# A change to a kernel

A Trainium2 kernel in raw Bass. Each change is traced through the code before it is run; then its result is given, and at the end why.

## The inputs

The reference program's inputs, by name, type and shape:

~~~text
x: float32 [8, 128, 512]
itok_B_0_7: int32 [8]
itok_B_2_6: int32 [8]
itok_B_0_23: int32 [8]
itok_Bx16_0_63: int32 [8, 16]
itok_B_207_1644: int32 [8]
L0_cond_W: float32 [512, 512]
L0_cond_Wr: float32 [8, 512]
L0_cond_A: float32 [8, 16, 512]
L0_cond_B: float32 [8, 512, 16]
L1_cond_W_gate: float32 [1376, 512]
L1_cond_W_up: float32 [1376, 512]
L1_cond_W_down: float32 [512, 1376]
L1_cond_A_gate: float32 [1, 16, 16, 512]
L1_cond_B_gate: float32 [1, 16, 1376, 16]
L1_cond_A_up: float32 [1, 16, 16, 512]
L1_cond_B_up: float32 [1, 16, 1376, 16]
L1_cond_A_down: float32 [1, 16, 16, 1376]
L1_cond_B_down: float32 [1, 16, 512, 16]
L2_cond_W: float32 [512, 512]
L2_cond_b: float32 [512]
L2_cond_lora_As: float32 [32, 512, 16]
L2_cond_lora_Bs: float32 [32, 16, 512]
L3_cond_Wq: float32 [4096, 512]
L3_cond_Wk: float32 [1024, 512]
L3_cond_Wv: float32 [1024, 512]
L3_cond_Wo: float32 [512, 4096]
L3_cond_q_norm_w: float32 [128]
L3_cond_k_norm_w: float32 [128]
L3_cond_k_cache: float32 [64, 32, 8, 128]
L3_cond_v_cache: float32 [64, 32, 8, 128]
~~~

## The kernel

This version passes the check below. Parts that the changes do not touch are left out, as marked.

~~~python
import concourse.bass as bass
from concourse import mybir
from contextlib import ExitStack
import numpy as np
P = 128
NB, T, D = 8, 128, 512
NT = NB * T
C = D // P
HALF = 512
E, R = 8, 16
F = 1376
FC = (F + P - 1) // P
FR = F - (FC - 1) * P
FG = F // R
HQ, HK, DH = 32, 8, 128
REP = HQ // HK
PAGES, PSIZE, NPP = 64, 32, 16
L = NPP * PSIZE
KC = L // P
KEYS = L + T
NGP = HK // 2
UNITS = 2 * NB
EPS = 1e-6
SCALE = 1.0 / float(np.sqrt(DH))
NEG = -1e30
TWO_PI = 2.0 * np.pi
ROUND = 1.5 * 2.0 ** 23
# ... lines 28 to 30 left out
K_ID, K_BM, K_IO, K_E, K_FR, K_P, K_END = 0, 128, 136, 648, 656, 720, 721
def constants():
    k = np.zeros((P, K_END), np.float32)
    k[:, K_ID:K_BM] = np.eye(P)
    k[:, K_BM:K_IO] = np.arange(P)[:, None] // R == np.arange(NB)[None]
    k[:, K_IO:K_E] = np.arange(L)[None]
    k[:, K_E:K_FR] = np.arange(E)[None]
    k[:, K_FR:K_P] = (np.float32(1.0) / np.power(np.float32(10000.0), np.arange(0, DH, 2, dtype=np.float32) / np.float32(DH)))[None]
    k[:, K_P] = np.arange(P)
    return k
fp32, i32, u32 = mybir.dt.float32, mybir.dt.int32, mybir.dt.uint32
ALU = mybir.AluOpType
ACT = mybir.ActivationFunctionType
AX = mybir.AxisListType
def build(nc, a, out):
    with ExitStack() as ctx:
        def sb(name, shape, dt=fp32):
            return ctx.enter_context(nc.sbuf_tensor(name, shape, dt))
        const = sb("const", [P, K_END])
        xT = sb("xT", [P, C, NT])
        ints = sb("ints", [P, 2, NB], i32)
        q_w = sb("q_w", [P, DH])
        k_w = sb("k_w", [P, DH])
        banks = ctx.enter_context(nc.psum_tensor("banks", [P, 8, 512], fp32))
        layers012(nc, a, const, xT, ints, q_w, k_w, banks)
        attention(nc, a, out, const, xT, ints, q_w, k_w, banks)
def layers012(nc, a, const, xT_b, ints, q_w, k_w, banks):
    ident = const[:, K_ID:K_BM]
    blockmask = const[:, K_BM:K_IO]
    def bank(n):
        return banks[:, n, :]
    with ExitStack() as part1:
        ctx = part1
        def sb(name, shape, dt=fp32, stack=ctx):
            return stack.enter_context(nc.sbuf_tensor(name, shape, dt))
        def sem(name):
            return ctx.enter_context(nc.semaphore(name))
        xT_a = sb("xT_a", [P, C, NT], stack=part1)
        RAW = 8
# ... lines 70 to 121 left out
        def rows(src, n, m=P):
            return src[n * P:n * P + m, :]
        def blockwise(dst, n, m=P):
            return dst[:, :, n * P:n * P + m]
# ... lines 126 to 145 left out
        def fr(n):
            return P if n < FC - 1 else FR
# ... lines 148 to 200 left out
        AD_TAIL = [g for g, (k, n) in enumerate(groups) if k == "ad" and 4 * n + 4 > FC - 1][0]
        GATHERED = 16 * (6 * NB + 2 * NB)
        block = ctx.enter_context(nc.Block())
        @block.sync
        def _(sp):
            sp.dma_start(const[:, :], a["shape_constants"]).then_inc(consts_in, 16)
            for k, g in sorted(ring_groups.items()):
                if k >= RAW:
                    prev = ring_groups[k - RAW]
                    sp.wait_ge(tr_filled[prev % 2], prev // 2 + 1)
                dst, src = load_of(g)
                sp.dma_start(dst, src).then_inc(raw_in[k % RAW], 16)
        @block.gpsimd
        def _(pool):
# ... lines 215 to 220 left out
            for b in range(NB):
                k = pool.value_load(idx[0:1, b:b + 1], min_val=0, max_val=15)
                rb = slice(R * b, R * b + R)
                def row(name):
                    return a[name][0][bass.ds(k, 1)].rearrange("o r d -> (o r) d")
                pool.dma_start(ag_raw[rb, :], row("L1_cond_A_gate")).then_inc(gath_in, 16)
                pool.dma_start(au_raw[rb, :], row("L1_cond_A_up")).then_inc(gath_in, 16)
# ... lines 228 to 236 left out
            for b in range(NB):
                k = pool.value_load(idx2[0:1, b:b + 1], min_val=0, max_val=31)
                pool.dma_start(a2T[:, :, R * b:R * b + R], a["L2_cond_lora_As"][bass.ds(k, 1)].rearrange("o (c p) r -> p (o c) r", p=P)).then_inc(gath_in, 16)
                pool.dma_start(b2R[R * b:R * b + R, :], a["L2_cond_lora_Bs"][bass.ds(k, 1)].rearrange("o r d -> (o r) d")).then_inc(gath_in, 16)
            pool.wait_ge(gath_in, GATHERED)
            pool.tensor_copy(bd_sorted, bd_raw.rearrange("p b s r -> p s b r"))
# ... lines 243 to 264 left out
            def all_copied(g):
                pe.wait_ge(tr_evac[0], (g + 1) // 2)
                pe.wait_ge(tr_evac[1], g // 2)
            def linear(wT, blocks, lhs_rank, x_of, rank_of, half):
                for n in range(C):
                    k = done["lin"]
                    if k >= 2:
                        pe.wait_ge(lin_evac, k - 1)
                    dst = bank(6 + k % 2)
                    for c, m in enumerate(blocks):
                        pe.matmul(dst, wT[0:m, c, n * P:(n + 1) * P], x_of(c, m, half), start=(c == 0), stop=False)
                    pe.matmul(dst, lhs_rank[:, n * P:(n + 1) * P], rank_of(half), start=False, stop=True).then_inc(lin_filled, 1)
                    done["lin"] += 1
            def rank_products(pairs, x, half):
                for n, w in enumerate(pairs):
                    for c in range(C):
                        last = pe.matmul(bank(2 + n), w[:, c, :], x[:, c, half * HALF:(half + 1) * HALF], start=(c == 0), stop=(c == C - 1))
                last.then_inc(rank_filled, 1)
# ... lines 283 to 337 left out
        def copy_out(eng, g):
            _, dst, src = transposes_of(g)
            eng.wait_ge(tr_filled[g % 2], g // 2 + 1)
            f = nc.scalar.copy if g % 2 == 0 else nc.vector.tensor_copy
            if g == AD_TAIL:
                f(dst, src)
                n = FC - 1
                dst, src = adT[0:FR, n, :], banks[0:FR, g % 2, (n % 4) * P:(n % 4 + 1) * P]
            f(dst, src).then_inc(tr_evac[g % 2], 1)
# ... lines 347 to 366 left out
            def link(ins):
                steps[0] += 1
                ins.then_inc(dve_step, 1)
                dve.wait_ge(dve_step, steps[0])
# ... lines 371 to 375 left out
            def per_tile(col):
                return col.to_broadcast([P, NB, E])
            link(nc.vector.tensor_tensor(rt[:, 1, :, :], e_index, per_tile(rt[:, 5, :, 0:1]), ALU.is_equal))
            dve.wait_ge(router_in, 1)
            link(nc.vector.scalar_tensor_tensor(logit[:, :, :], rt[:, 1, :, :], 5.0,
                                                bank(4)[:, 0:NB * E].rearrange("p (t e) -> p t e", t=NB), ALU.mult, ALU.add))
            for t in range(NB):
                last = nc.vector.max(top[:, t, :], logit[:, t, :])
            link(last)
            for t in range(NB):
                last = nc.vector.max_index(topi[:, t, :], top[:, t, :], logit[:, t, :])
            link(last)
            link(nc.vector.tensor_copy(rt[:, 5, :, 0:2], topi[:, :, 0:2]))
            nc.vector.tensor_tensor(rt[:, 0, :, 0], top[:, :, 1], top[:, :, 0], ALU.subtract).then_inc(router_d, 1)
            dve.wait_ge(router_exp, 1)
            link(nc.vector.tensor_scalar(rt[:, 0, :, 2], rt[:, 0, :, 1], 1.0, None, ALU.add))
            link(nc.vector.reciprocal(rt[:, 0, :, 3], rt[:, 0, :, 2]))
            link(nc.vector.tensor_tensor(rt[:, 0, :, 4], rt[:, 0, :, 1], rt[:, 0, :, 3], ALU.mult))
            for k in range(2):
                link(nc.vector.tensor_tensor(rt[:, 1 + k, :, :], e_index, per_tile(rt[:, 5, :, k:k + 1]), ALU.is_equal))
                link(nc.vector.tensor_tensor(rt[:, 3 + k, :, :], rt[:, 1 + k, :, :], per_tile(rt[:, 0, :, 3 + k:4 + k]), ALU.mult))
            link(nc.vector.tensor_tensor(rt[:, 1, :, :], rt[:, 3, :, :], rt[:, 4, :, :], ALU.add))
            nc.vector.tensor_copy(gate16.rearrange("p t e r -> p (t e) r"),
                                  rt[:, 1, :, :].rearrange("p t (e o) -> p (t e) o", o=1).to_broadcast([P, NB * E, R])).then_inc(gates_ready, 1)
            dve.wait_ge(rank_filled, 1)
            dve.wait_ge(gateT_evac, 1)
            nc.vector.tensor_tensor(rank_act[:, 0, 0:HALF], bank(2), xT_b[:, 0, 0:HALF], ALU.mult)
            nc.vector.tensor_tensor(rank_act[:, 0, HALF:], bank(3), xT_b[:, 0, HALF:], ALU.mult).then_inc(rank_evac, 1)
            for g in range(END0 + 1 - END0 % 2, END1, 2):
                copy_out(dve, g)
            def block_of(x, k):
                return x[:, k % C, (k // C % 2) * HALF:(k // C % 2 + 1) * HALF]
            def residual(k, dst, src):
                dve.wait_ge(lin_filled, k + 1)
                nc.vector.tensor_tensor(block_of(dst, k), bank(6 + k % 2), block_of(src, k), ALU.add).then_inc(lin_evac, 1)
            def own_rows(srcs, half, scale, n_rank):
                dve.wait_ge(rank_filled, n_rank)
                for k, src in enumerate(srcs):
                    for b in range(HALF // T):
                        t = half * HALF + b * T
                        last = nc.vector.tensor_scalar(rank_act[:, k, t:t + T], src[:, b * T:(b + 1) * T],
                                                       blockmask[:, t // T:t // T + 1], scale, ALU.mult, ALU.mult)
                last.then_inc(rank_evac, 1)
            for k in range(2 * C):
                residual(k, xT_b, xT_a)
            n_rank = 1
            n = 0
            for half in range(2):
                n_rank += 1
                own_rows([bank(2), bank(3)], half, 0.5, n_rank)
                for fc in range(FC):
                    m = fr(fc)
                    dve.wait_ge(silu_done, n + 1)
                    nc.vector.tensor_tensor(act_T[0:m, fc, :], silu[0:m, n % 2, :], bank(3 + 2 * (n % 2))[0:m, :], ALU.mult).then_inc(gu_evac, 1)
                    n += 1
                n_rank += 1
                own_rows([bank(2)], half, 0.5, n_rank)
                for k in range((2 + half) * C, (3 + half) * C):
                    residual(k, xT_a, xT_b)
            for half in range(2):
                n_rank += 1
                own_rows([bank(2)], half, 2.0, n_rank)
                for k in range((4 + half) * C, (5 + half) * C):
                    dve.wait_ge(lin_filled, k + 1)
                    nc.vector.scalar_tensor_tensor(block_of(xT_b, k), bank(6 + k % 2), bias2[:, k % C:k % C + 1], block_of(xT_a, k),
                                                   ALU.add, ALU.add).then_inc(lin_evac, 1)
def attention(nc, a, out, const, xT, ints, q_w, k_w, banks):
    ident = const[:, K_ID:K_BM]
    key_index = const[:, K_IO:K_E]
    def bank(n):
        return banks[:, n, :]
    QKV, OUT, SNEW = bank(0), bank(2), bank(5)
    flat01 = banks[:, 0:2, :].rearrange("p n c -> p (n c)")
    QK5 = flat01[:, 0:5 * DH].rearrange("p (h d) -> p h d", h=5)
    KV = bank(1)[:, 0:2 * DH]
    VN = bank(1)[:, DH:2 * DH]
    KTN = bank(1)[:, 2 * DH:3 * DH]
    with ExitStack() as ctx:
        def sb(name, shape, dt=fp32):
            return ctx.enter_context(nc.sbuf_tensor(name, shape, dt))
        acc = sb("acc", [P, NB, D])
        lens = sb("lens", [P, NB])
        pages = sb("pages", [1, NB * NPP], i32)
        tabs = sb("tabs", [P, NB, 4, DH])
        ang = sb("ang", [P, 4, NB * DH // 2])
        wq_raw = sb("wq_raw", [P, 8, D])
        wkv_raw = sb("wkv_raw", [P, 4, D])
        wo_raw = sb("wo_raw", [P, C, 2 * REP * DH])
        wqT = sb("wqT", [P, C, 2 * REP * DH])
        wkvT = sb("wkvT", [P, C, 2, 2 * DH])
        woT = sb("woT", [P, 2 * REP, D])
        xb = sb("xb", [P, C, T])
        tab = sb("tab", [P, 4, DH])
        len_b = sb("len_b", [P, 1])
        k_raw = sb("k_raw", [P, KC, 2, DH])
        v_raw = sb("v_raw", [P, KC, 2, DH])
        mask = sb("mask", [P, L])
        sq = sb("sq", [P, 5, DH])
        ss = sb("ss", [P, 3, 5])
        half_power = sb("half_power", [P, 5])
        qn = sb("qn", [P, 5, DH])
        rope_a = sb("rope_a", [P, 5, DH])
        rope_b = sb("rope_b", [P, 5, DH])
        qr = sb("qr", [P, 5, DH])
        qT = [sb(f"qT{s}", [P, REP, T]) for s in range(2)]
        kT = [sb(f"kT{s}", [P, KEYS]) for s in range(2)]
        v_new = [sb(f"v_new{s}", [P, DH]) for s in range(2)]
        probs = [sb(f"probs{s}", [P, REP, KEYS]) for s in range(2)]
        stat = sb("stat", [P, 2, 4, REP])
        sums = sb("sums", [P, 2, 4, REP])
        pT = [sb(f"pT{s}", [P, REP, T]) for s in range(2)]
        inv_rows = sb("inv_rows", [P, REP, DH])
        invT = sb("invT", [P, REP, T])
        oT = sb("oT", [P, REP, T])
        per_unit = {}
        def sem(name, n=0):
            s = ctx.enter_context(nc.semaphore(name))
            if n:
                per_unit[name] = (s, n)
            return s
        pages_in, tabs_ready, ang_ready, sin_ready = sem("pages_in"), sem("tabs_ready"), sem("ang_ready"), sem("sin_ready")
        x_filled, x_evac = [sem("x_filled0"), sem("x_filled1")], [sem("x_evac0"), sem("x_evac1")]
        w_in = sem("w_in")
        wt_filled, wt_evac = [sem("wt_filled0"), sem("wt_filled1")], [sem("wt_evac0"), sem("wt_evac1")]
        row_in, k_in, v_in = sem("row_in"), sem("k_in"), sem("v_in")
        step = sem("step")
        pstep = sem("pstep")
        out_stored = sem("out_stored")
        proj_filled = sem("proj_filled", 1)
        squared = sem("squared", 1)
        ms_ready = sem("ms_ready", 1)
        inv_rms = sem("inv_rms", 1)
        qn_ready = sem("qn_ready", 1)
        roped = sem("roped", 1)
        ktc_filled, ktc_evac = sem("ktc_filled", 1), sem("ktc_evac", 1)
        qt_filled, qt_evac = sem("qt_filled", 1), sem("qt_evac", 1)
        ktn_filled, ktn_evac = sem("ktn_filled", 1), sem("ktn_evac", 1)
        snew_filled = sem("snew_filled", 1)
        s_filled = sem("s_filled", REP)
        masked = sem("masked", REP)
        nmax_ready = sem("nmax_ready", REP)
        exp_done = sem("exp_done", REP)
        pt_filled = [sem(f"pt_filled{c}", 1) for c in range(KC + 1)]
        pt_evac = [sem(f"pt_evac{c}", 1) for c in range(KC + 1)]
        pv_done = sem("pv_done", KC + 1)
        inv_ready = sem("inv_ready", 1)
        inv_filled, inv_evac = sem("inv_filled", 1), sem("inv_evac", 1)
        o_ready = sem("o_ready", 1)
        out_filled, out_evac = sem("out_filled", 1), sem("out_evac", 1)
        newmax, total, summed = sem("newmax", 1), sem("total", 2), sem("summed", 1)
        mask_ready = sem("mask_ready")
        count = {s.name: n for s, n in per_unit.values()}
        def wait(eng, s, u, n=None):
            k = count[s.name]
            eng.wait_ge(s, (u + 2) * k + (k if n is None else n))
        def before_first(eng, sems):
            for s in sems:
                eng.sem_inc(s, 2 * count[s.name])
        def row_count(u, n):
            return (u + 2) * (n // 2)
        def loops(eng, prepare, front, scores, tail, both, last_both):
            with eng.Fori(0, NGP) as g:
                prepare(g)
                u0 = g * UNITS
                front(u0, 0, 0, True)
                scores(u0, 0, 0)
                front(u0 + 1, 1, 0, False)
                with eng.Fori(0, NB - 1) as b:
                    u = u0 + 2 * b
                    both(u + 1, 1, b)
                    both(u + 2, 0, b + 1)
                last_both(u0 + UNITS - 1, 1, NB - 1)
                tail(u0 + UNITS - 1, 1, NB - 1, True)
        def weights_place(n):
            if n < 8:
                return wqT[:, :, n * P:(n + 1) * P]
            if n < 12:
                j, k = (n - 8) % 2, (n - 8) // 2
                return wkvT[:, :, j, k * DH:(k + 1) * DH]
            return woT[:, (n % 2) * REP:(n % 2 + 1) * REP, (n - 12) // 2 * P:((n - 12) // 2 + 1) * P]
        def pt_slot_free(eng, u, c):
            wait(eng, pv_done, u - 1) if c < 2 else wait(eng, pv_done, u, c - 1)
        block = ctx.enter_context(nc.Block())
        @block.sync
        def _(sp):
            sp.dma_start(pages[:, :], a["itok_Bx16_0_63"].rearrange("(o b) n -> o (b n)", o=1)).then_inc(pages_in, 16)
            sp.wait_ge(pages_in, 16)
            sp.wait_ge(tabs_ready, 2)
            wq = a["L3_cond_Wq"].rearrange("(g n p) d -> g p n d", g=NGP, p=P)
            wk = a["L3_cond_Wk"].rearrange("(g n p) d -> g p n d", g=NGP, p=P)
            wv = a["L3_cond_Wv"].rearrange("(g n p) d -> g p n d", g=NGP, p=P)
            wo = a["L3_cond_Wo"].rearrange("(o p) (g k) -> g p o k", p=P, g=NGP)
            def one(w, g):
                return w[bass.ds(g, 1)].rearrange("o p n d -> (o p) n d")
            with sp.Fori(0, NGP) as g:
                for par in range(2):
                    sp.wait_ge(wt_filled[par], g * 10 + 1)
                sp.dma_start(wq_raw[:, :, :], one(wq, g)).then_inc(w_in, 16)
                sp.dma_start(wkv_raw[:, 0:2, :], one(wk, g)).then_inc(w_in, 16)
                sp.dma_start(wkv_raw[:, 2:4, :], one(wv, g)).then_inc(w_in, 16)
                sp.dma_start(wo_raw[:, :, :], one(wo, g)).then_inc(w_in, 16)
                with sp.Fori(0, NB) as b:
                    u = g * UNITS + 2 * b
                    wait(sp, proj_filled, u - 1)
                    sp.dma_start(xb[:, :, :], xT[:, :, bass.ds(b * T, T)]).then_inc(row_in, 16)
                    wait(sp, roped, u - 1)
                    sp.dma_start(tab[:, :, :], tabs[:, bass.ds(b, 1), :, :].rearrange("p o k d -> p (o k) d")).then_inc(row_in, 16)
                    wait(sp, masked, u - 1)
                    sp.dma_start(len_b[:, :], lens[:, bass.ds(b, 1)]).then_inc(row_in, 16)
                    wait(sp, ktc_filled, u - 1)
                    for n in range(NPP):
                        page = sp.value_load(pages[0:1, bass.ds(b * NPP + n, 1)], min_val=0, max_val=PAGES - 1)
                        sp.dma_start(k_raw[PSIZE * (n % 4):PSIZE * (n % 4 + 1), n // 4, :, :],
                                     a["L3_cond_k_cache"][bass.ds(page, 1), :, bass.ds(2 * g, 2), :].rearrange("o s h d -> (o s) h d")).then_inc(k_in, 16)
                    wait(sp, pv_done, u - 1)
                    for n in range(NPP):
                        page = sp.value_load(pages[0:1, bass.ds(b * NPP + n, 1)], min_val=0, max_val=PAGES - 1)
                        sp.dma_start(v_raw[PSIZE * (n % 4):PSIZE * (n % 4 + 1), n // 4, :, :],
                                     a["L3_cond_v_cache"][bass.ds(page, 1), :, bass.ds(2 * g, 2), :].rearrange("o s h d -> (o s) h d")).then_inc(v_in, 16)
            wait(sp, out_evac, NGP * UNITS - 1)
            sp.dma_start(out.rearrange("b t d -> t b d"), acc[:, :, :]).then_inc(out_stored, 16)
            sp.wait_ge(out_stored, 16)
        @block.tensor
        def _(pe):
            before_first(pe, [proj_filled, ktc_filled, qt_filled, ktn_filled, snew_filled, s_filled, *pt_filled, pv_done, inv_filled, out_filled])
            for s in wt_filled:
                pe.sem_inc(s, 1)
            for t in range(NB):
                if t >= 2:
                    pe.wait_ge(x_evac[t % 2], t // 2)
                for c in range(C):
                    last = pe.transpose(bank(6 + t % 2)[:, c * P:(c + 1) * P], xT[:, c, t * T:(t + 1) * T], ident)
                last.then_inc(x_filled[t % 2], 1)
            pe.wait_ge(x_evac[0], NB // 2)
            pe.wait_ge(x_evac[1], NB // 2)
            def prepare(g):
                pe.wait_ge(w_in, (g + 1) * 64)
                for n in range(20):
                    dst = bank(6 + n % 2)
                    if n < 2:
                        wait(pe, (pt_evac[KC], inv_evac)[n], g * UNITS - 1)
                    else:
                        pe.wait_ge(wt_evac[n % 2], g * 10 + n // 2)
                    for c in range(C):
                        if n < 8:
                            src = wq_raw[:, n, c * P:(c + 1) * P]
                        elif n < 12:
                            src = wkv_raw[:, n - 8, c * P:(c + 1) * P]
                        else:
                            src = wo_raw[:, (n - 12) // 2, ((n % 2) * C + c) * P:((n % 2) * C + c + 1) * P]
                        last = pe.transpose(dst[:, c * P:(c + 1) * P], src, ident)
                    last.then_inc(wt_filled[n % 2], 1)
                pe.wait_ge(wt_evac[0], (g + 1) * 10)
                pe.wait_ge(wt_evac[1], (g + 1) * 10)
            def project(u, j, b, first):
                if j == 0:
                    pe.wait_ge(row_in, row_count(u, 48))
                wait(pe, ktn_evac, u - 1)
                for c in range(C):
                    pe.matmul(QKV, xb[:, c, :], wqT[:, c, j * REP * DH:(j + 1) * REP * DH], start=(c == 0), stop=(c == C - 1))
                for c in range(C):
                    last = pe.matmul(KV, xb[:, c, :], wkvT[:, c, j, :], start=(c == 0), stop=(c == C - 1))
                last.then_inc(proj_filled, 1)
            def cached_keys(u, j, b):
                if j == 0:
                    pe.wait_ge(k_in, row_count(u, 16 * NPP))
                wait(pe, pt_evac[KC], u - 2)
                for c in range(KC):
                    last = pe.transpose(bank(6)[:, c * P:(c + 1) * P], k_raw[:, c, j, :], ident)
                last.then_inc(ktc_filled, 1)
            def queries(u):
                wait(pe, roped, u)
                wait(pe, inv_evac, u - 2)
                for h in range(REP):
                    last = pe.transpose(bank(7)[:, h * T:(h + 1) * T], qr[:, h, :], ident)
                last.then_inc(qt_filled, 1)
                wait(pe, qn_ready, u)
                pe.transpose(KTN, qr[:, REP, :], ident).then_inc(ktn_filled, 1)
            def front(u, j, b, first):
                project(u, j, b, first)
                cached_keys(u, j, b)
                queries(u)
            def scores(u, s, b):
                q, k = qT[s], kT[s]
                wait(pe, qt_evac, u)
                wait(pe, ktn_evac, u)
                wait(pe, ktc_evac, u)
                wait(pe, exp_done, u - 1)
                for h in range(REP):
                    last = pe.matmul(SNEW[:, h * T:(h + 1) * T], q[:, h, :], k[:, L:KEYS], start=True, stop=True)
                last.then_inc(snew_filled, 1)
                for h in range(REP):
                    if h < 2:
                        wait(pe, masked, u - 1, h + 3)
                    else:
                        wait(pe, masked, u, h - 1)
                    pe.matmul(bank(3 + h % 2), q[:, h, :], k[:, 0:L], start=True, stop=True).then_inc(s_filled, 1)
            def values(u, j, c):
                wait(pe, pt_evac[c], u)
                if c == 0:
                    wait(pe, out_evac, u - 1)
                v = v_raw[:, c, j, :] if c < KC else v_new[j][:, :]
                pe.matmul(OUT, v, pT[c % 2][:, :, :].rearrange("p h t -> p (h t)"), start=(c == 0), stop=(c == KC)).then_inc(pv_done, 1)
            def attend(u, j, last_unit):
                wait(pe, exp_done, u)
                if j == 0:
                    pe.wait_ge(v_in, row_count(u, 16 * NPP))
                for c in range(KC + 1):
                    if c == 0:
                        wait(pe, pt_evac[KC], u - 1) if last_unit else wait(pe, ktc_evac, u + 1)
                    elif c == 1:
                        wait(pe, inv_evac, u - 1) if last_unit else wait(pe, qt_evac, u + 1)
                    else:
                        wait(pe, pt_evac[c - 2], u)
                    for h in range(REP):
                        last = pe.transpose(bank(6 + c % 2)[:, h * T:(h + 1) * T], probs[j][:, h, c * P:(c + 1) * P], ident)
                    last.then_inc(pt_filled[c], 1)
                    if c >= 1:
                        values(u, j, c - 1)
                wait(pe, inv_ready, u)
                wait(pe, pt_evac[KC - 1], u)
                for h in range(REP):
                    last = pe.transpose(bank(7)[:, h * T:(h + 1) * T], inv_rows[:, h, :], ident)
                last.then_inc(inv_filled, 1)
                values(u, j, KC)
            def project_out(u, j):
                wait(pe, o_ready, u)
                for h in range(REP):
                    last = pe.matmul(OUT, oT[:, h, :], woT[:, j * REP + h, :], start=(h == 0), stop=(h == REP - 1))
                last.then_inc(out_filled, 1)
            def tail(u, j, b, last_unit):
                attend(u, j, last_unit)
                project_out(u, j)
            def both(u, j, b):
                scores(u, j, b)
                attend(u - 1, 1 - j, False)
                project(u + 1, 1 - j, b, False)
                cached_keys(u + 1, 1 - j, b)
                project_out(u - 1, 1 - j)
                queries(u + 1)
            def last_both(u, j, b):
                scores(u, j, b)
                tail(u - 1, 1 - j, b, True)
            loops(pe, prepare, front, scores, tail, both, last_both)
        @block.scalar
        def _(act):
            before_first(act, [squared, ktc_evac, exp_done, pt_evac[0], pt_evac[2], pt_evac[4]])
            act.wait_ge(ang_ready, 1)
            nc.scalar.activation(ang[:, 0:2, :], ang[:, 0:2, :], ACT.Sin).then_inc(sin_ready, 1)
            for t in range(0, NB, 2):
                act.wait_ge(x_filled[0], t // 2 + 1)
                nc.scalar.copy(acc[:, t, :], bank(6)).then_inc(x_evac[0], 1)
            def prepare(g):
                for n in range(0, 20, 2):
                    act.wait_ge(wt_filled[0], g * 10 + n // 2 + 2)
                    nc.scalar.copy(weights_place(n), bank(6).rearrange("p (c t) -> p c t", c=C)).then_inc(wt_evac[0], 1)
            def squares(u, j):
                wait(act, proj_filled, u)
                wait(act, pv_done, u - 2)
                nc.scalar.copy(v_new[j][:, :], VN)
                wait(act, ms_ready, u - 1)
                nc.scalar.activation(sq[:, :, :], QK5, ACT.Square).then_inc(squared, 1)
            def cached_keys(u, j):
                wait(act, ktc_filled, u)
                wait(act, s_filled, u - 2)
                nc.scalar.copy(kT[j][:, 0:L], bank(6)).then_inc(ktc_evac, 1)
            def exps(u, s, h):
                wait(act, nmax_ready, u, h + 1)
                p = probs[s]
                nc.scalar.activation(p[:, h, 0:L], p[:, h, 0:L], ACT.Exp, bias=stat[:, s, 2, h:h + 1], scale=SCALE,
                                     accum_out=sums[:, s, 0, h:h + 1])
                nc.scalar.activation(p[:, h, L:KEYS], SNEW[:, h * T:(h + 1) * T], ACT.Exp, bias=stat[:, s, 2, h:h + 1], scale=SCALE,
                                     accum_out=sums[:, s, 1, h:h + 1]).then_inc(exp_done, 1)
            def probs_out(u, c):
                wait(act, pt_filled[c], u)
                pt_slot_free(act, u, c)
                nc.scalar.copy(pT[c % 2][:, :, :].rearrange("p h t -> p (h t)"), bank(6)).then_inc(pt_evac[c], 1)
            def front(u, j, b, first):
                squares(u, j)
                cached_keys(u, j)
            def scores(u, s, b):
                for h in range(REP):
                    exps(u, s, h)
            def tail(u, j, b, last_unit):
                for c in (0, 2, 4):
                    probs_out(u, c)
            def last_both(u, j, b):
                exps(u, j, 0)
                exps(u, j, 1)
                probs_out(u - 1, 0)
                exps(u, j, 2)
                probs_out(u - 1, 2)
                exps(u, j, 3)
                probs_out(u - 1, 4)
            def both(u, j, b):
                last_both(u, j, b)
                squares(u + 1, 1 - j)
                cached_keys(u + 1, 1 - j)
            loops(act, prepare, front, scores, tail, both, last_both)
        @block.gpsimd
        def _(pool):
            before_first(pool, [inv_rms, roped])
            pool.memset(half_power[:, :], -0.5).then_inc(pstep, 1)
            pool.wait_ge(pstep, 1)
            def front(u, j, b, first):
                if j == 0:
                    pool.wait_ge(row_in, row_count(u, 48))
                wait(pool, ms_ready, u)
                wait(pool, qn_ready, u - 1)
                nc.gpsimd.tensor_tensor(ss[:, 2, :], ss[:, 1, :], half_power[:, :], ALU.pow).then_inc(inv_rms, 1)
                wait(pool, qn_ready, u)
                h = DH // 2
                nc.gpsimd.tensor_tensor(rope_a[:, 0:REP, :], qn[:, 0:REP, :], tab[:, 0:1, :].to_broadcast([P, REP, DH]), ALU.mult)
                nc.gpsimd.tensor_tensor(rope_a[:, REP, :], qn[:, REP, :], tab[:, 1, :], ALU.mult)
                for lo, of in ((0, h), (h, 0)):
                    nc.gpsimd.tensor_tensor(rope_b[:, 0:REP, lo:lo + h], qn[:, 0:REP, of:of + h], tab[:, 2:3, lo:lo + h].to_broadcast([P, REP, h]), ALU.mult)
                    last = nc.gpsimd.tensor_tensor(rope_b[:, REP, lo:lo + h], qn[:, REP, of:of + h], tab[:, 3, lo:lo + h], ALU.mult)
                last.then_inc(pstep, 1)
                pool.wait_ge(pstep, u + 2)
                wait(pool, ktn_filled, u - 1)
                nc.gpsimd.tensor_tensor(qr[:, :, :], rope_a[:, :, :], rope_b[:, :, :], ALU.add).then_inc(roped, 1)
            def nothing(*_):
                pass
            def both(u, j, b):
                front(u + 1, 1 - j, b, False)
            loops(pool, nothing, front, nothing, nothing, both, nothing)
        @block.vector
        def _(dve):
            before_first(dve, [ms_ready, qn_ready, qt_evac, ktn_evac, masked, nmax_ready, pt_evac[1], pt_evac[3], inv_ready, inv_evac, o_ready, out_evac, newmax, total, summed])
            n = [0]
            def link(ins):
                n[0] += 1
                ins.then_inc(step, 1)
                dve.wait_ge(step, n[0])
            link(nc.vector.tensor_copy(lens[:, :], ints[:, 1, :]))
            pos = ang[:, 3, 0:NB]
            link(nc.vector.tensor_scalar(pos, lens[:, :], const[:, K_P:K_P + 1], None, ALU.add))
            f = ang[:, 2, :].rearrange("p (b i) -> p b i", b=NB)
            link(nc.vector.tensor_tensor(f, pos.rearrange("p (b o) -> p b o", o=1).to_broadcast([P, NB, DH // 2]),
                                         const[:, K_FR:K_P].rearrange("p (o i) -> p o i", o=1).to_broadcast([P, NB, DH // 2]), ALU.mult))
            for k, shift in ((0, 0.0), (1, 0.25)):
                turns, r = ang[:, 3, :], ang[:, k, :]
                link(nc.vector.tensor_scalar(turns, ang[:, 2, :], 1.0 / TWO_PI, shift, ALU.mult, ALU.add))
                link(nc.vector.tensor_scalar(turns, turns, ROUND, None, ALU.add))
                link(nc.vector.tensor_scalar(turns, turns, -ROUND, None, ALU.add))
                link(nc.vector.scalar_tensor_tensor(r, turns, -C1, ang[:, 2, :], ALU.mult, ALU.add))
                link(nc.vector.scalar_tensor_tensor(r, turns, -C2, r, ALU.mult, ALU.add))
                link(nc.vector.scalar_tensor_tensor(r, turns, -C3, r, ALU.mult, ALU.add))
                link(nc.vector.tensor_scalar(r, r, TWO_PI * shift, None, ALU.add))
                last = nc.vector.tensor_scalar(r, r, 3.1415925, -3.1415925, ALU.min, ALU.max)
                if k == 0:
                    link(last)
            last.then_inc(ang_ready, 1)
            dve.wait_ge(sin_ready, 1)
            h = DH // 2
            def rows_of(x, lo):
                return x[:, lo:lo + h].rearrange("p (o i) -> p o i", o=1).to_broadcast([P, NB, h])
            sin, cos = (ang[:, k, :].rearrange("p (b i) -> p b i", b=NB) for k in range(2))
            for k, w in enumerate((q_w, k_w)):
                nc.vector.tensor_tensor(tabs[:, :, k, 0:h], cos, rows_of(w, 0), ALU.mult)
                nc.vector.tensor_tensor(tabs[:, :, k, h:DH], cos, rows_of(w, h), ALU.mult)
                nc.vector.scalar_tensor_tensor(tabs[:, :, 2 + k, 0:h], sin, -1.0, rows_of(w, h), ALU.mult, ALU.mult)
                nc.vector.tensor_tensor(tabs[:, :, 2 + k, h:DH], sin, rows_of(w, 0), ALU.mult).then_inc(tabs_ready, 1)
            for t in range(1, NB, 2):
                dve.wait_ge(x_filled[1], t // 2 + 1)
                nc.vector.tensor_copy(acc[:, t, :], bank(7)).then_inc(x_evac[1], 1)
            def prepare(g):
                for m in range(1, 20, 2):
                    dve.wait_ge(wt_filled[1], g * 10 + m // 2 + 2)
                    nc.vector.tensor_copy(weights_place(m), bank(7).rearrange("p (c t) -> p c t", c=C)).then_inc(wt_evac[1], 1)
            def row_mask(u):
                dve.wait_ge(row_in, row_count(u, 48))
                nc.vector.tensor_scalar(mask[:, :], key_index, len_b[:, 0:1], NEG, ALU.is_ge, ALU.mult).then_inc(mask_ready, 1)
                dve.wait_ge(mask_ready, (u + 2) // 2)
            def maxima(u, s):
                if s == 0:
                    row_mask(u)
                wait(dve, snew_filled, u)
                wait(dve, exp_done, u - 1)
                nc.vector.tensor_reduce(stat[:, s, 0, :], SNEW.rearrange("p (h k) -> p h k", h=REP), AX.X, ALU.max).then_inc(newmax, 1)
                wait(dve, newmax, u)
                wait(dve, pt_filled[KC], u - 2)
                for h in range(REP):
                    wait(dve, s_filled, u, h + 1)
                    nc.vector.tensor_tensor_reduce(out=probs[s][:, h, 0:L], in0=bank(3 + h % 2), in1=mask[:, :], scale=1.0,
                                                   scalar=stat[:, s, 0, h:h + 1], op0=ALU.add, op1=ALU.max,
                                                   accum_out=stat[:, s, 1, h:h + 1]).then_inc(masked, 1)
                    wait(dve, masked, u, h + 1)
                    nc.vector.tensor_scalar(stat[:, s, 2, h:h + 1], stat[:, s, 1, h:h + 1], -SCALE, None, ALU.mult).then_inc(nmax_ready, 1)
            def inverse_sums(u, s):
                wait(dve, exp_done, u)
                nc.vector.tensor_tensor(sums[:, s, 2, :], sums[:, s, 0, :], sums[:, s, 1, :], ALU.add).then_inc(total, 1)
                wait(dve, total, u, 1)
                nc.vector.reciprocal(sums[:, s, 3, :], sums[:, s, 2, :]).then_inc(total, 1)
                wait(dve, total, u, 2)
                wait(dve, inv_filled, u - 1)
                nc.vector.tensor_copy(inv_rows[:, :, :], sums[:, s, 3, :].rearrange("p (h o) -> p h o", o=1).to_broadcast([P, REP, DH])).then_inc(inv_ready, 1)
            def probs_out(u, c):
                wait(dve, pt_filled[c], u)
                pt_slot_free(dve, u, c)
                nc.vector.tensor_copy(pT[c % 2][:, :, :].rearrange("p h t -> p (h t)"), bank(7)).then_inc(pt_evac[c], 1)
            def normalise(u):
                wait(dve, inv_filled, u)
                nc.vector.tensor_copy(invT[:, :, :].rearrange("p h t -> p (h t)"), bank(7)).then_inc(inv_evac, 1)
                wait(dve, inv_evac, u)
                wait(dve, pv_done, u)
                wait(dve, out_filled, u - 1)
                nc.vector.tensor_tensor(oT[:, :, :].rearrange("p h t -> p (h t)"), OUT, invT[:, :, :].rearrange("p h t -> p (h t)"), ALU.mult).then_inc(o_ready, 1)
            def norms(u):
                wait(dve, squared, u)
                nc.vector.tensor_reduce(ss[:, 0, :], sq[:, :, :], AX.X, ALU.add).then_inc(summed, 1)
                wait(dve, summed, u)
                wait(dve, inv_rms, u - 1)
                nc.vector.tensor_scalar(ss[:, 1, :], ss[:, 0, :], 1.0 / DH, EPS, ALU.mult, ALU.add).then_inc(ms_ready, 1)
                wait(dve, inv_rms, u)
                wait(dve, roped, u - 1)
                nc.vector.tensor_tensor(qn[:, :, :], QK5, ss[:, 2, :].rearrange("p (h o) -> p h o", o=1).to_broadcast([P, 5, DH]), ALU.mult).then_inc(qn_ready, 1)
            def add_out(u, b):
                wait(dve, out_filled, u)
                wait(dve, out_evac, u - 1)
                o = acc[:, bass.ds(b, 1), :].rearrange("p o d -> p (o d)")
                nc.vector.tensor_tensor(o, OUT, o, ALU.add).then_inc(out_evac, 1)
            def queries_out(u, s):
                wait(dve, qt_filled, u)
                wait(dve, s_filled, u - 2)
                nc.vector.tensor_copy(qT[s][:, :, :].rearrange("p h t -> p (h t)"), bank(7)).then_inc(qt_evac, 1)
                wait(dve, ktn_filled, u)
                nc.vector.tensor_copy(kT[s][:, L:KEYS], KTN).then_inc(ktn_evac, 1)
            def front(u, j, b, first):
                norms(u)
                queries_out(u, j)
            def scores(u, s, b):
                maxima(u, s)
            def attend(u, s):
                inverse_sums(u, s)
                probs_out(u, 1)
                probs_out(u, 3)
                normalise(u)
            def tail(u, j, b, last_unit):
                attend(u, j)
                add_out(u, b)
            def both(u, j, b):
                maxima(u, j)
                attend(u - 1, 1 - j)
                norms(u + 1)
                add_out(u - 1, b if j == 1 else b - 1)
                queries_out(u + 1, 1 - j)
            def last_both(u, j, b):
                maxima(u, j)
                tail(u - 1, 1 - j, b, True)
            loops(dve, prepare, front, scores, tail, both, last_both)
_INS = ['x', 'itok_B_0_7', 'itok_B_2_6', 'itok_B_0_23', 'itok_Bx16_0_63', 'itok_B_207_1644', 'L0_cond_W', 'L0_cond_Wr', 'L0_cond_A',
        'L0_cond_B', 'L1_cond_W_gate', 'L1_cond_W_up', 'L1_cond_W_down', 'L1_cond_A_gate', 'L1_cond_B_gate', 'L1_cond_A_up',
        'L1_cond_B_up', 'L1_cond_A_down', 'L1_cond_B_down', 'L2_cond_W', 'L2_cond_b', 'L2_cond_lora_As', 'L2_cond_lora_Bs',
        'L3_cond_Wq', 'L3_cond_Wk', 'L3_cond_Wv', 'L3_cond_Wo', 'L3_cond_q_norm_w', 'L3_cond_k_norm_w', 'L3_cond_k_cache',
        'L3_cond_v_cache']
def kernel(**inputs):
    import numpy as _np
    import concourse.bacc as _bacc
    from concourse import mybir as _mybir
    from concourse.bass_utils import run_bass_kernel_spmd as _run
    nc = _bacc.Bacc("TRN2", target_bir_lowering=False, num_devices=1)
    arrays, args = {}, {}
    given = {name: _np.ascontiguousarray(inputs[name]) for name in _INS}
    given["shape_constants"] = constants()
    for name, x in given.items():
        arrays[f"in_{name}"] = x
        args[name] = nc.dram_tensor(f"in_{name}", x.shape, _mybir.dt.from_np(x.dtype), kind="ExternalInput").ap()
    out = nc.dram_tensor("out_0", (NB, T, D), _mybir.dt.float32, kind="ExternalOutput").ap()
    build(nc, args, out)
    r = _run(nc, [arrays], core_ids=[0])
    return r.results[0]["out_0"]
~~~

## The check

Each version is built for the chip and then run in the instruction-level simulator with its race detector on. The run must end, and the outputs must be finite and agree with the reference within bounds. A version can fail by a data race, a semaphore race, a deadlock, NaN or inf, wrong values, a read of memory that it has not written, or a refusal by the build. The simulator fills memory that was never written with NaN and refuses most reads of bytes that still belong to an earlier tile.

## Change 1, to the kernel above

~~~diff
--- before.py
+++ after.py
@@ -470,6 +470,7 @@
         k_raw = sb("k_raw", [P, KC, 2, DH])
         v_raw = sb("v_raw", [P, KC, 2, DH])
         mask = sb("mask", [P, L])
+        unused = sb("unused", [P, 1])
         sq = sb("sq", [P, 5, DH])
         ss = sb("ss", [P, 3, 5])
         half_power = sb("half_power", [P, 5])
@@ -576,22 +577,22 @@
                 sp.dma_start(wo_raw[:, :, :], one(wo, g)).then_inc(w_in, 16)
                 with sp.Fori(0, NB) as b:
                     u = g * UNITS + 2 * b
+                    row_pages = [sp.value_load(pages[0:1, bass.ds(b * NPP + n, 1)], min_val=0, max_val=PAGES - 1) for n in range(NPP)]
                     wait(sp, proj_filled, u - 1)
                     sp.dma_start(xb[:, :, :], xT[:, :, bass.ds(b * T, T)]).then_inc(row_in, 16)
                     wait(sp, roped, u - 1)
-                    sp.dma_start(tab[:, :, :], tabs[:, bass.ds(b, 1), :, :].rearrange("p o k d -> p (o k) d")).then_inc(row_in, 16)
+                    table = tabs[:, bass.ds(b, 1), :, :].rearrange("p o k d -> p (o k) d")
+                    sp.dma_start(tab[:, :, :], table).then_inc(row_in, 16)
                     wait(sp, masked, u - 1)
+                    wait(sp, ktc_filled, u - 1)
                     sp.dma_start(len_b[:, :], lens[:, bass.ds(b, 1)]).then_inc(row_in, 16)
-                    wait(sp, ktc_filled, u - 1)
                     for n in range(NPP):
-                        page = sp.value_load(pages[0:1, bass.ds(b * NPP + n, 1)], min_val=0, max_val=PAGES - 1)
                         sp.dma_start(k_raw[PSIZE * (n % 4):PSIZE * (n % 4 + 1), n // 4, :, :],
-                                     a["L3_cond_k_cache"][bass.ds(page, 1), :, bass.ds(2 * g, 2), :].rearrange("o s h d -> (o s) h d")).then_inc(k_in, 16)
+                                     a["L3_cond_k_cache"][bass.ds(row_pages[n], 1), :, bass.ds(2 * g, 2), :].rearrange("o s h d -> (o s) h d")).then_inc(k_in, 16)
                     wait(sp, pv_done, u - 1)
                     for n in range(NPP):
-                        page = sp.value_load(pages[0:1, bass.ds(b * NPP + n, 1)], min_val=0, max_val=PAGES - 1)
                         sp.dma_start(v_raw[PSIZE * (n % 4):PSIZE * (n % 4 + 1), n // 4, :, :],
-                                     a["L3_cond_v_cache"][bass.ds(page, 1), :, bass.ds(2 * g, 2), :].rearrange("o s h d -> (o s) h d")).then_inc(v_in, 16)
+                                     a["L3_cond_v_cache"][bass.ds(row_pages[n], 1), :, bass.ds(2 * g, 2), :].rearrange("o s h d -> (o s) h d")).then_inc(v_in, 16)
             wait(sp, out_evac, NGP * UNITS - 1)
             sp.dma_start(out.rearrange("b t d -> t b d"), acc[:, :, :]).then_inc(out_stored, 16)
             sp.wait_ge(out_stored, 16)
@@ -857,6 +858,7 @@
                 wait(dve, pt_filled[KC], u - 2)
                 for h in range(REP):
                     wait(dve, s_filled, u, h + 1)
+                    nc.vector.memset(unused[:, :], 0.0)
                     nc.vector.tensor_tensor_reduce(out=probs[s][:, h, 0:L], in0=bank(3 + h % 2), in1=mask[:, :], scale=1.0,
                                                    scalar=stat[:, s, 0, h:h + 1], op0=ALU.add, op1=ALU.max,
                                                    accum_out=stat[:, s, 1, h:h + 1]).then_inc(masked, 1)
~~~

### Trace

1. Hunks in order.
   - `unused = sb("unused", [P, 1])`: a new fp32 SBUF tensor, 4 bytes per partition, placed after `mask`.
   - SP loop: sixteen `value_load`s are hoisted into `row_pages` at the head of each row, replacing 32 loads. The `tab` source gets the name `table`. `wait(sp, ktc_filled, u - 1)` moves above the `len_b` DMA. The K and V DMAs index `row_pages[n]`.
   - DVE `maxima`: `nc.vector.memset(unused[:, :], 0.0)` before each `tensor_tensor_reduce`, with no increment.

2. Space, in bytes per partition.
   - Outer tensors: 2884 + 16384 + 64 + 512 + 512 = 20356.
   - Attention: `acc`, `tabs`, `wq_raw`, `wo_raw`, `wqT`, `woT` 98304; `ang`, `wkv_raw`, `wkvT` 24576; `lens`, `pages` 544; `xb`, `tab` 4096; `len_b` 4; `k_raw`, `v_raw` 8192; `mask` 2048; `sq` 2560; `ss`, `half_power` 80; `qn`, `rope_a`, `rope_b`, `qr` 10240; `qT` 4096; `kT` 5120; `v_new` 1024; `probs` 20480; `stat`, `sums` 256; `pT` 4096; `inv_rows`, `invT`, `oT` 6144. Sum 191860.
   - Total before 212216, after 212220. The Trainium skill's SBUF page gives about 208 KiB usable, about 212,800 bytes, so about 600 remain.
   - Rounding to 32 bytes adds 28 for `const`, 28 for `len_b`, 4 for `ss`, 12 for `half_power` and 28 for `unused`: 212320. It fits.

3. Do the hoisted loads read `pages` after it is written? The head of the SP block has `sp.wait_ge(pages_in, 16)`, the full count of its one DMA, and nothing else writes `pages`. Row 0 loads columns 0 to 15, row 3 columns 48 to 63, row 7 columns 112 to 127, within 128. `row_pages[n]` is rebuilt inside the `b` loop, and K and V both use page n of row b, as before. The values are unchanged.

4. Can sixteen live registers be refused? Both versions are unrolled over n; the earlier one made 32 loads, now 16, but all 16 stay live until the V transfers, beside `g`, `b` and address terms. The Trainium skill does not state the register count. No printed line shows an overflow; this remains a residual build risk.

5. Does the moved wait make a cycle? For u = 0, `wait(sp, ktc_filled, -1)` asks for 2 and `before_first` adds 2; `masked` asks for 8 and gets 8. Both pass.
   - For u = 2, SP needs `ktc_filled` of unit 1. PE issues that in `front(u0 + 1, ...)`, needing only row 0. It needs `masked` of unit 1 as well, which follows `scores(1)`, which itself waits on `ktc_evac` of unit 1, hence after `ktc_filled` of unit 1. The moved wait is implied by the `masked` wait just above it.
   - For u = 16, unit 15 is served by `last_both` and again its key transpose precedes its scores. Row 7 of a group, u = 14, follows the middle pattern. No cycle appears.

6. Are the guarded buffers still protected? `len_b` is written after `masked` of u - 1, so `row_mask` of the earlier row has read it. `k_raw` still follows `ktc_filled`, and `v_raw` follows `pv_done`. `xb` and `tab` keep their waits; `table` is the same access pattern. `row_in` still gets 48 per row in the same order, so `row_count(u, 48)` is 48 at u = 0, 96 at u = 2 and 768 at u = 30.

7. Is the memset legal and ordered? VectorE writes fp32 SBUF at a 4-byte address; there is no input and the output starts in quadrant 0. Nobody reads `unused`. Are two writes of it unordered? Memset h is followed on the strictly FIFO VectorE queue by the reduce that increments `masked`, and `wait(dve, masked, u, h + 1)` stands before memset h + 1. At h = 3 the same wait precedes the next unit's h = 0. That wait separates each pair.

8. Does the memset disturb its neighbours? The reduce reads `bank(3 + h % 2)`, `mask` and `stat[:, s, 0]`, covered by `s_filled`, `mask_ready` and `newmax`. The wait on `s_filled` comes before the memset, and the reduce still follows it. The memset touches none of these bytes and no PSUM bank. `masked` stays at four per unit.

9. The printed lines give no failure. The riskiest new access is the repeated memset of `unused`, closed by `wait(dve, masked, u, h + 1)`; the hoisted loads are closed by `sp.wait_ge(pages_in, 16)`. The register count is the one open risk. A pass is forecast.

Verdict before the run: it passes the check (chance of passing: 88 in 100).

### Result

The version passed the check.

## Why change 1 passed

A near version deadlocked:

~~~text
DeadlockException: Deadlock detected!
simulate(): machine quiescent with 6 timeline(s) still parked — deadlock:
  Core 0: PE waits for SP, SP waits for PE.
  The program has branches, so an instruction said to be still to come may never run.
  Core 0: PE is stuck at I-2942 (EventSemaphore, just before kernel.py:638): row_in (Sem144) is 112 and must be >= 128. SP I-1917 (DMACopy, kernel.py:581) adds 16 on each pass of its loop, and SP is stuck in that loop at I-4276; 3 more instructions would add to it.
[cut]
~~~

From that version to this one (the hunks that bear on the fault; 2 others are left out):

~~~diff
--- before.py
+++ after.py
@@ -578,22 +578,20 @@
                 with sp.Fori(0, NB) as b:
                     u = g * UNITS + 2 * b
+                    row_pages = [sp.value_load(pages[0:1, bass.ds(b * NPP + n, 1)], min_val=0, max_val=PAGES - 1) for n in range(NPP)]
                     wait(sp, proj_filled, u - 1)
                     sp.dma_start(xb[:, :, :], xT[:, :, bass.ds(b * T, T)]).then_inc(row_in, 16)
                     wait(sp, roped, u - 1)
                     table = tabs[:, bass.ds(b, 1), :, :].rearrange("p o k d -> p (o k) d")
-                    sp.dma_start(tab[:, 0:2, :], table[:, 0:2, :]).then_inc(row_in, 16)
+                    sp.dma_start(tab[:, :, :], table).then_inc(row_in, 16)
                     wait(sp, masked, u - 1)
                     wait(sp, ktc_filled, u - 1)
                     sp.dma_start(len_b[:, :], lens[:, bass.ds(b, 1)]).then_inc(row_in, 16)
                     for n in range(NPP):
-                        page = sp.value_load(pages[0:1, bass.ds(b * NPP + n, 1)], min_val=0, max_val=PAGES - 1)
                         sp.dma_start(k_raw[PSIZE * (n % 4):PSIZE * (n % 4 + 1), n // 4, :, :],
-                                     a["L3_cond_k_cache"][bass.ds(page, 1), :, bass.ds(2 * g, 2), :].rearrange("o s h d -> (o s) h d")).then_inc(k_in, 16)
+                                     a["L3_cond_k_cache"][bass.ds(row_pages[n], 1), :, bass.ds(2 * g, 2), :].rearrange("o s h d -> (o s) h d")).then_inc(k_in, 16)
                     wait(sp, pv_done, u - 1)
-                    sp.dma_start(tab[:, 2:4, :], table[:, 2:4, :]).then_inc(row_in, 16)
                     for n in range(NPP):
-                        page = sp.value_load(pages[0:1, bass.ds(b * NPP + n, 1)], min_val=0, max_val=PAGES - 1)
                         sp.dma_start(v_raw[PSIZE * (n % 4):PSIZE * (n % 4 + 1), n // 4, :, :],
-                                     a["L3_cond_v_cache"][bass.ds(page, 1), :, bass.ds(2 * g, 2), :].rearrange("o s h d -> (o s) h d")).then_inc(v_in, 16)
+                                     a["L3_cond_v_cache"][bass.ds(row_pages[n], 1), :, bass.ds(2 * g, 2), :].rearrange("o s h d -> (o s) h d")).then_inc(v_in, 16)
             wait(sp, out_evac, NGP * UNITS - 1)
             sp.dma_start(out.rearrange("b t d -> t b d"), acc[:, :, :]).then_inc(out_stored, 16)
@@ -633,5 +631,5 @@
             def project(u, j, b, first):
                 if j == 0:
-                    pe.wait_ge(row_in, row_count(u, 64))
+                    pe.wait_ge(row_in, row_count(u, 48))
                 wait(pe, ktn_evac, u - 1)
                 for c in range(C):
~~~

The place most likely to break is the order of SP's row transfers against PE's pipeline. PE runs `both(1)` as `scores(1)`, `attend(0)`, `project(2)`; `attend(1)`, which completes `pv_done` for unit 1, comes only in `both(2)`. So no `row_in` transfer for row 1 may stand behind `wait(sp, pv_done, u - 1)`.

The near version put the `tab[:, 2:4, :]` load there, with `row_count(u, 64)` in PE's wait in `project`. At u = 2 PE needs 128; row 0 gives 64 and the three earlier loads of row 1 give 48. That is the message's `row_in` 112 against 128, with "PE waits for SP, SP waits for PE". The printed part of the message does not name SP's semaphore, but 112 means that the `len_b` load of row 1 has landed, and the only wait in SP's code between that load and the `tab[:, 2:4, :]` load is `wait(sp, pv_done, u - 1)`.

Here `sp.dma_start(tab[:, :, :], table).then_inc(row_in, 16)` loads all four tables earlier, so three loads and `row_count(u, 48)` give 96 at u = 2. The `len_b` load, last of the three, waits for `masked` and `ktc_filled` of unit 1. Both follow from `front(1)` and `scores(1)`, before `project(2)`. Only `v_in` remains behind `pv_done`, and PE waits for it in `attend(2)`, after `attend(1)`.

The deciding rule comes from the code: an increment must not be queued behind a wait whose producer follows the consumer's own wait.

The trace in hindsight. Steps 5 and 6 decided it: 5 shows that the moved `ktc_filled` wait is implied by `masked`, and 6 recounts `row_in` as 48, 96 and 768, matching `row_count(u, 48)`. The space sum recounts to 212220 bytes, with about 600 left.

One gap: neither step sets PE's `project(2)` wait against `pv_done` of unit 1, the cycle that stopped the near version, so the riskiest place in step 9 was not this one. The pass settles for the build the doubt of step 4 about sixteen live page values; that doubt rested on an unstated register count. A chip run is not run.

To carry over. When loads or waits are moved in a DMA loop that feeds a pipelined consumer, list every load counted by one semaphore and check that no wait ahead of them needs work that the consumer issues after its own wait on that count.
